# A change to a kernel

A Trainium2 kernel in raw Bass for eight cores. Each change is traced through the code before it is run; then its result is given, and at the end why.

## The inputs

From the reference program:

~~~python
kernel_name = 'mk_adaln_d1_jaxref_1024_0f520a'
def setup_inputs(seed: int = 0):
    np.random.seed(seed)
    _w = jnp.asarray
    def _L0_attn_setup():
        import math
        import jax, jax.numpy as jnp
        import numpy as np
        NUM_BUCKETS = 32
        MAX_DISTANCE = 128
        HEADS = 16
        D_MODEL = 1024
        SEQ = 1024
        BATCH = 4
        SCALE = (D_MODEL // HEADS) ** (-0.5)
        def _rel_pos_bucket_causal(seq_len):
            pos = jnp.arange(seq_len)
            n = jnp.maximum(pos[:, None] - pos[None, :], 0)
            max_exact = NUM_BUCKETS // 2
            val_large = max_exact + (jnp.log(jnp.maximum(n, 1).astype(jnp.float32) / max_exact) / math.log(MAX_DISTANCE / max_exact) * (NUM_BUCKETS - max_exact)).astype(jnp.int32)
            val_large = jnp.minimum(val_large, NUM_BUCKETS - 1)
            return jnp.where(n < max_exact, n, val_large)
        key = jax.random.key(seed)
        ks = jax.random.split(key, 6)
        s = 0.02
        return {'x': jax.random.normal(ks[0], (BATCH, SEQ, D_MODEL), jnp.float32), 'Wq': jax.random.normal(ks[1], (D_MODEL, D_MODEL), jnp.float32) * s, 'bq': jnp.zeros((D_MODEL,), jnp.float32), 'Wk': jax.random.normal(ks[2], (D_MODEL, D_MODEL), jnp.float32) * s, 'bk': jnp.zeros((D_MODEL,), jnp.float32), 'Wv': jax.random.normal(ks[3], (D_MODEL, D_MODEL), jnp.float32) * s, 'bv': jnp.zeros((D_MODEL,), jnp.float32), 'Wo': jax.random.normal(ks[4], (D_MODEL, D_MODEL), jnp.float32) * s, 'bo': jnp.zeros((D_MODEL,), jnp.float32), 'rel_emb': jax.random.normal(ks[5], (NUM_BUCKETS, HEADS), jnp.float32) * s}
    _L0_attn_in = _L0_attn_setup()
    def _L0_ffn_setup():
        import jax, jax.numpy as jnp
        import numpy as np
        IN_F = 1024
        OUT_F = 1024
        B, S = (8, 4096)
        def _pack_ternary(tern):
            enc = (tern + 1.0).astype(jnp.int32).reshape(-1)
            return (enc[0::4] | enc[1::4] << 2 | enc[2::4] << 4 | enc[3::4] << 6).astype(jnp.int32)
        key = jax.random.key(seed)
        kx, kw = jax.random.split(key)
        x = jax.random.normal(kx, (B, S, IN_F), dtype=jnp.float32)
        w = jax.random.normal(kw, (OUT_F, IN_F), dtype=jnp.float32) * 0.02
        scale = jnp.maximum(jnp.mean(jnp.abs(w)), 1e-05)
        wn = w / scale
        tern = jnp.sign(wn) * (jnp.abs(wn) > 0.5).astype(jnp.float32)
        packed = _pack_ternary(tern)
        bias = jnp.zeros((OUT_F,), dtype=jnp.float32)
        return {'x': x, 'packed_weight': packed, 'weight_scale': scale.reshape(1), 'bias': bias}
    _L0_ffn_in = _L0_ffn_setup()
    _L0_c = _w((lambda *s: np.random.randn(*s).astype(np.float32) * 0.05)(8, 1024))
    _L0_wmod = _w((lambda *s: np.random.randn(*s).astype(np.float32) * 0.05)(1024, 6 * 1024) * (1024 ** -0.5))
    _d = {
        "L0_attn_x": _L0_attn_in["x"],
        "L0_attn_Wq": _L0_attn_in["Wq"],
        "L0_attn_bq": _L0_attn_in["bq"],
        "L0_attn_Wk": _L0_attn_in["Wk"],
        "L0_attn_bk": _L0_attn_in["bk"],
        "L0_attn_Wv": _L0_attn_in["Wv"],
        "L0_attn_bv": _L0_attn_in["bv"],
        "L0_attn_Wo": _L0_attn_in["Wo"],
        "L0_attn_bo": _L0_attn_in["bo"],
        "L0_attn_rel_emb": _L0_attn_in["rel_emb"],
        "L0_ffn_packed_weight": _L0_ffn_in["packed_weight"],
        "L0_ffn_weight_scale": _L0_ffn_in["weight_scale"],
        "L0_ffn_bias": _L0_ffn_in["bias"],
        "L0_c": _L0_c,
        "L0_wmod": _L0_wmod,
    }
    _x0 = _d["L0_attn_x"]
    _d["L0_attn_x"] = jax.random.normal(jax.random.fold_in(jax.random.key(seed), 1), (8, 2048, 1024), dtype=_x0.dtype)
    del _x0
    return _d
~~~

## The kernel

This version passes the check below. Parts that the changes do not touch are left out, as marked.

~~~python
import math
from contextlib import ExitStack
import ml_dtypes
import numpy as np
import concourse.bass as bass
import concourse.mybir as mybir
from concourse.ap import AP
from concourse.bass_utils import run_bass_kernel_spmd
F32 = mybir.dt.float32
F32R = mybir.dt.float32r
BF16 = mybir.dt.bfloat16
F16 = mybir.dt.float16
# ... lines 13 to 16 left out
SEQ = 2048
D = 1024
NH = 16
NT = SEQ // 128
NCH = D // 128
NP = NH // 2
NQC = SEQ // 512
# ... lines 24 to 28 left out
MULTIPLY = (12, 14, 18, 24)
STEPS = [(qc, d, kt) for qc in range(NQC) for d in range(NP) for kt in range(4 * qc + 4)]
STEP_NO = {s: i for i, s in enumerate(STEPS)}
NEAR = [s for s in STEPS if s[2] - 4 * s[0] >= -1]
NEAR_NO = {s: i for i, s in enumerate(NEAR)}
PSUM_KINDS = ("T1", "K", "Q", "V", "O", "T2", "F", "MG", "WB", "SD")
def _blk(qc, d, which):
    return BLOCK_NO[which, max(qc, 1), d]
# ... lines 37 to 50 stand in the diff
            ("O", t + 3, 0), ("OE", t + 2, 0), ("OE", t + 2, 1), ("Z2", t + 1), ("QZ", t), ("O", t + 3, 1),
            ("H2", t + 1), ("T2", t), ("Z2", t + 2), ("QZ", t + 1), ("B", t), ("OE", t + 3, 0), ("OE", t + 3, 1),
            ("F", t, 0), ("F", t, 1), ("H2", t + 2), ("T2", t + 1), ("Z2", t + 3), ("B", t + 1), ("QZ", t + 2),
            ("F", t + 1, 0), ("F", t + 1, 1), ("H2", t + 3), ("T2", t + 2), ("B", t + 2), ("QZ", t + 3),
            ("F", t + 2, 0), ("F", t + 2, 1), ("B", t + 3), ("T2", t + 3), ("F", t + 3, 0), ("F", t + 3, 1)]
def _project(pr):
    more = [t for t in (2 * pr + 2, 2 * pr + 3) if t < NT]
# ... lines 58 to 115 stand in the diff
def _make_order():
    order = []
    blocks, loads = [], []
    def put_out(item):
        order.append(("out", item))
        if item[0] == "O" and item[2] == 1:
            order.append(("R2", item[1]))
        if item[0] == "F" and item[2] == 1:
            order.append(("ST", item[1]))
            if item[1] + 3 < NT - 1:
# ... lines 126 to 169 stand in the diff
            if item[0] == "Z1":
# ... lines 171 to 188 stand in the diff
    loads.clear()
    end = len(STEPS) - 1
    order += [("SU", end), ("NM", end)]
    for item in AFTER:
        order.append(item)
        if item[0] == "OE":
            put_out(("O", *item[1:]))
        elif item[0] == "RB":
            order.append(("NX", end))
        elif item[0] in PSUM_KINDS and item[0] != "O":
            put_out(item)
    return order
# ... lines 201 to 215 stand in the diff
HT_BY_A = [i[1] for i in ORDER if i[0] == "out" and i[1][0] == "T1" and i[1] not in HT_BY_V]
MG_READ = [2, 4, 6, 8, 9, 10, 11, 12]
PAIRS_BEFORE = {s: sum(1 for c, d, kt in STEPS[:s] if kt == 4 * c + 3) for s in range(len(STEPS))}
# ... lines 219 to 230 left out
def build_nc():
# ... lines 232 to 241 left out
    bqc_d = dt("bqc", [128, 8], F32, kind="ExternalInput")
    bkc_d = dt("bkc", [128, 8], F32, kind="ExternalInput")
# ... lines 244 to 256 left out
    def place(name, shape, dtp, offset):
        return nc.alloc_sbuf_tensor_at(name, shape, dtp, offset=offset)
    def sb(name, shape, dtp):
        size = {F32: 4, F32R: 4, I32: 4, BF16: 2, F16: 2}[dtp] * int(np.prod(shape[1:]))
        at = state["at"]
        state["at"] = at + -(-size // 32) * 32
        return place(name, shape, dtp, at), at
    with ExitStack() as ctx:
        sK, at_k = sb("sK", [128, NQC, NP, 512], BF16)
        sV, at_v = sb("sV", [128, NT, NH, 65], BF16)
        sQ0, at_q0 = sb("sQ0", [128, NP, 512], BF16)
        sQ1, _ = sb("sQ1", [128, NP, 512], BF16)
        sQ = [sQ0, sQ1]
        hT0, _ = sb("hT0", [128, NCH, 512], BF16)
        sz, _ = sb("sz", [128, 2, D], BF16)
        wv, _ = sb("wv_s", [128, 2, NCH, 512], BF16)
        wo, at_wo = sb("wo_s", [128, NCH, D], BF16)
# ... lines 274 to 280 stand in the diff
        q16, at_q = sb("q16", [128, D], F16)
# ... lines 282 to 290 stand in the diff
        srb, _ = sb("srb", [128, 2, 512], BF16)
        eye, _ = sb("eye_s", [128, 128], BF16)
        eyeh, _ = sb("eyeh_s", [128, 128], F16)
        sbqc, _ = sb("sbqc", [128, 8], F32)
        sbkc, _ = sb("sbkc", [128, 8], F32)
        sbvc, _ = sb("sbvc", [128, 8], F32)
        sccol, _ = sb("sccol", [128, 8], F32)
        ssil, _ = sb("ssil", [128, 8], F32)
        csil2, _ = sb("csil2", [128, 8, 2], F32R)
        a1c, _ = sb("a1c", [128, 16], F32)
        swsc, _ = sb("swsc", [128, 1], F32)
        pwr, _ = sb("pwr", [128, 1], F32)
        bv16, _ = sb("bv16", [128, 8], BF16)
        ones, _ = sb("ones", [1, 128], BF16)
        one2, _ = sb("one2", [1, 2], F32R)
        st6, _ = sb("st6", [128, 2, 2, 6], F32)
        st2, _ = sb("st2", [128, 2, 2], F32)
        rstd, _ = sb("rstd", [128, 2], F32)
        snm, _ = sb("snm", [128, 2], F32)
        st6b, _ = sb("st6b", [128, 2, 2, 6], F32)
        st2b, _ = sb("st2b", [128, 2, 2], F32)
        rstdb, _ = sb("rstdb", [128, 2], F32)
        snmb, _ = sb("snmb", [128, 2], F32)
        sam, _ = sb("sam", [128, 2], F32)
        srm, _ = sb("srm", [128, 2], F32)
        srs, _ = sb("srs", [128, 2], F32)
        skap, _ = sb("skap", [128, 4], F32)
# ... lines 318 to 323 left out
        ssr = place("ssr", [1, 2, 512], F32R, at_wqk)
# ... lines 325 to 345 left out
        p_o = ps("p_o", [128, 1024])
        p_f = [ps(f"p_f{i}", [128, 512]) for i in range(2)]
        def out_of(item, dtp=F32):
            b = BANK[item]
            n = 512 if dtp == F32 else 1024
            if b < 2:
                return p_f[b].bitcast(dtp)[:] if dtp != F32 else p_f[b][:]
            t = p_s[(b - 2) // 2]
            t = t.bitcast(dtp) if dtp != F32 else t
            return t[:, n * (b % 2):n * (b % 2) + n]
# ... lines 356 to 361 left out
        l_ccol, l_bqc, l_bkc, l_bvc, l_wsc = (sem(n) for n in ("l_ccol", "l_bqc", "l_bkc", "l_bvc", "l_wsc"))
# ... lines 363 to 365 left out
        l_wv0, l_wv1, l_bo, l_fb, l_pk, l_out = (sem(n) for n in ("l_wv0", "l_wv1", "l_bo", "l_fb", "l_pk", "l_out"))
# ... lines 367 to 370 left out
        l_wqk = [sem(f"l_wqk{i}") for i in range(12)]
        l_den, l_rec = sem("l_den"), sem("l_rec")
        l_rb = [sem(f"l_rb{i}") for i in range(2)]
        l_wst = [sem(f"l_wst{i}") for i in range(2)]
        t_tau, t_m1, t_ht, t_k, t_q, t_v = (sem(n) for n in ("t_tau", "t_m1", "t_ht", "t_k", "t_q", "t_v"))
        t_wb, t_s, t_pv, t_o, t_t2, t_f = (sem(n) for n in ("t_wb", "t_s", "t_pv", "t_o", "t_t2", "t_f"))
        t_mk, t_sd, t_rb = sem("t_mk"), sem("t_sd"), sem("t_rb")
        v_set, a_sil, a_tau, v_m1, v_ht, v_k, v_q, a_v = (
            sem(n) for n in ("v_set", "a_sil", "a_tau", "v_m1", "v_ht", "v_k", "v_q", "a_v"))
        v_bn1, v_st1, g_r1, a_z1, a_ht = (sem(n) for n in ("v_bn1", "v_st1", "g_r1", "a_z1", "a_ht"))
        a_p, v_p, a_sum, v_num, v_rec, v_nrm = (sem(n) for n in ("a_p", "v_p", "a_sum", "v_num", "v_rec", "v_nrm"))
        v_mg, v_gat, v_wo, v_un, v_wf, v_bo, v_ca, v_cb, v_one = (
# ... lines 383 to 388 left out
        def out_wait(e, g):
            if g[0] == "T1" and g in HT_BY_V:
                e.wait_ge(v_ht, 4 * (HT_BY_V.index(g) + 1))
            elif g[0] == "T1":
                e.wait_ge(a_ht, 4 * (HT_BY_A.index(g) + 1))
            elif g[0] == "K":
                e.wait_ge(v_k, NTH[g])
            elif g[0] == "Q":
                e.wait_ge(v_q, NTH[g])
            elif g[0] == "V":
                e.wait_ge(a_v, NTH[g])
            elif g[0] == "MG":
                e.wait_ge(v_mg, MG_READ[g[1]])
            elif g[0] == "WB":
                e.wait_ge(v_ca, NTH[g])
            elif g[0] == "SD":
                e.wait_ge(v_rec, 2 * NP * NQC - 1)
            elif g[0] == "O":
                e.wait_ge(v_o, NTH[g])
            elif g[0] == "T2" and g[1] < 12:
                e.wait_ge(v_qt, NTH[g])
            elif g[0] == "T2":
                e.wait_ge(a_qt, NTH[g] - 12)
            elif g[0] == "F":
                e.wait_ge(v_y, NTH[g])
        def columns_wait(e, pr):
            e.wait_ge(v_ht, 4 * sum(1 for g in HT_BY_V if g[1] <= pr))
            e.wait_ge(a_ht, 4 * sum(1 for g in HT_BY_A if g[1] <= pr))
# ... lines 417 to 426 left out
        def tensor(e):
            def bank(item, dtp=F32):
                if BANK[item] >= 2 and item[0] in ("O", "SD", "T2", "F"):
                    e.wait_ge(a_p, len(STEPS))
                if PREV[item] is not None:
                    out_wait(e, PREV[item])
                return out_of(item, dtp)
            e.wait_ge(l_rel, 16)
            e.wait_ge(l_oh, 16)
            e.matmul(p_o[0:16, 0:128], srel[:], soh[:], start=True, stop=True).then_inc(t_tau, 1)
            def first_columns(j):
                if j == 0:
                    e.wait_ge(v_set, 5)
                elif j == 4:
                    e.wait_ge(v_set, 6)
# ... lines 442 to 448 left out
            def transposes(pr, g):
                pb = bank(("T1", pr, g), BF16)
                e.wait_ge(a_z1, 2 * pr + 2)
                if pr == 0:
                    e.wait_ge(l_eye, 16)
                for ci in range(4):
                    for i in range(2):
# ... lines 456 to 484 stand in the diff
                        c = 2 * k + i
# ... lines 486 to 499 stand in the diff
                if kt == 0:
                    e.wait_ge(v_q, NTH[("Q", qc, d)])
                if kt % 4 == 0:
                    e.wait_ge(v_k, NTH[("K", kt // 4, d)])
                if s >= 2:
                    e.wait_ge(a_p, s - 1)
                else:
                    for g in GROUPS:
                        if BANK[g] >= 2 and ORDER.index(g) < FIRST_QK:
                            out_wait(e, g)
# ... lines 510 to 515 left out
            def weighted(s):
                qc, d, kt = STEPS[s]
                qoff = max(0, 128 * kt - 512 * qc)
                if STEPS[s] in NEAR_NO:
                    e.wait_ge(v_p, NEAR_NO[STEPS[s]] + 1)
                else:
                    e.wait_ge(a_p, s + 1)
                e.wait_ge(a_v, NTH[("V", kt, d // 4)])
                if s == 0:
                    e.wait_ge(v_set, 1)
                if STEPS[s] == (3, 0, 12):
                    e.wait_ge(v_one, 1)
                if kt == 0 and s:
# ... lines 529 to 549 stand in the diff
                    e.wait_ge(v_nrm, NP * NQC + 1)
                e.matmul(out_of(("O", t, half)), sQ[1][:, NCH - 1, 128 * (t % 4):128 * (t % 4 + 1)],
                         wo[:, NCH - 1, 512 * half:512 * (half + 1)], start=False, stop=True).then_inc(t_o, 1)
            def sums_by_rows():
                pb = bank(("SD",))
                e.wait_ge(a_sum, NP * NQC)
                e.wait_ge(v_set, 13)
# ... lines 557 to 560 left out
            def inverses_for_all():
                e.wait_ge(v_rec, 2 * NP * NQC)
                e.wait_ge(v_num, 2 * NP * NQC)
# ... lines 564 to 567 left out
            def transposed_integers(t):
                pb = bank(("T2", t), F16)
                e.wait_ge(a_q, t + 1)
                if t == 0:
                    e.wait_ge(l_eyeh, 16)
# ... lines 573 to 608 stand in the diff
                    sums_by_rows()
                elif item[0] == "RB":
# ... lines 611 to 618 stand in the diff
            e.memset(stau[:, 0:127], -1e30).then_inc(v_set, 1)
            e.memset(stau[:, 240:384], 0.0).then_inc(v_set, 1)
            e.wait_ge(a_sil, 1)
            e.tensor_copy(csil2[:], ssil[:].unsqueeze(2).to_broadcast([128, 8, 2])).then_inc(v_set, 1)
            e.wait_ge(t_tau, 1)
            e.tensor_copy(st5[:], p_o[0:16, 0:128]).then_inc(v_set, 1)
            e.wait_ge(v_set, 6)
            e.tensor_scalar(st5[:], st5[:], st5[:, 127:128], None, ALU.subtract).then_inc(v_set, 1)
            e.wait_ge(v_set, 7)
            e.tensor_copy(stau[:, 127:240], st5[:, 0:113]).then_inc(v_set, 1)
            e.wait_ge(a_tau, 1)
            e.tensor_copy(staub[:], stau[:]).then_inc(v_set, 1)
            e.tensor_copy(csilb[:], ssil[:].unsqueeze(2).to_broadcast([128, 8, 128])).then_inc(v_set, 1)
            e.memset(ones[:], 1.0).then_inc(v_set, 1)
            e.memset(sinv[0:1, 0:2], 1.0).then_inc(v_set, 1)
            e.wait_ge(v_set, 12)
            e.tensor_copy(one2[:], sinv[0:1, 0:2]).then_inc(v_set, 1)
# ... lines 636 to 650 left out
            def out_transposes(pr, g):
                qc = pr // 2
                pb = out_of(("T1", pr, g), BF16)
# ... lines 654 to 670 left out
                e.tensor_scalar(sK[:, qc, d, :], out_of(("K", qc, d)),
                                sbkc[:, d:d + 1], None, ALU.add).then_inc(v_k, 1)
# ... lines 673 to 678 left out
                e.tensor_scalar(sQ[qc % 2][:, d, :], out_of(("Q", qc, d)),
                                sbqc[:, d:d + 1], None, ALU.add).then_inc(v_q, 1)
            def out_rows(g):
                row, half = g // 2, g % 2
                pb = out_of(("MG", g))
# ... lines 684 to 739 left out
            def out_bias_row(half):
                e.wait_ge(t_wb, half + 1)
                e.wait_ge(v_bo, 1)
                e.tensor_add(cAr[:, 512 * half:512 * (half + 1)], out_of(("WB", half))[0:1, :],
                             brow[:, 512 * half:512 * (half + 1)]).then_inc(v_ca, 1)
            def last_ones():
                e.wait_ge(v_cb, 1)
                e.wait_ge(v_wf, 8)
                e.memset(sV[:, 12:16, :, 64:65], 1.0).then_inc(v_one, 1)
            def near(s):
                if STEPS[s] not in NEAR_NO:
                    return
                qc, d, kt = STEPS[s]
                if qc == 0 and kt == 0 and d in (0, 2):
                    e.wait_ge(l_E[d // 2], 16)
# ... lines 755 to 761 stand in the diff
                e.wait_ge(t_pv, s + 1)
                for hb in (0, 1):
                    o = 64 * hb
                    e.tensor_copy(sQ[qc % 2][o:o + 64, d, :], p_o[0:64, 512 * hb:512 * (hb + 1)]).then_inc(v_num, 1)
            def invert(s):
                n = PAIRS_BEFORE[s]
                e.wait_ge(l_den, 16 * (n + 1))
                e.reciprocal(sinv[:], sden[:]).then_inc(v_rec, 1)
# ... lines 770 to 773 left out
            def invert_last():
                n = NP * NQC - 1
                e.wait_ge(t_sd, 1)
                e.reciprocal(sinv[:], out_of(("SD",))[:, 0:16].rearrange("p (i o) -> p i o", o=2)[:, :, 0]).then_inc(v_rec, 1)
# ... lines 778 to 799 left out
                e.tensor_add(x, x, out_of(("O", t, half))).then_inc(v_o, 1)
# ... lines 801 to 838 left out
                e.tensor_scalar(qT[:, t % 2, :], out_of(("T2", t), F16),
                                float(ROUND), None, ALU.subtract).then_inc(v_qt, 1)
# ... lines 841 to 845 left out
                e.scalar_tensor_tensor(xr(t)[:, cols], out_of(("F", t, half)), skap[:, t % 4:t % 4 + 1], xr(t)[:, cols],
                                       ALU.mult, ALU.add).then_inc(v_y, 1)
# ... lines 848 to 895 left out
        def scalar(e):
            e.wait_ge(l_ccol, 16)
            e.activation(ssil[:], sccol[:], AF.Silu, bias=F0, scale=F1).then_inc(a_sil, 1)
            e.wait_ge(v_set, 8)
            e.activation(stau[:], stau[:], AF.Exp, bias=F0, scale=F1).then_inc(a_tau, 1)
            def exponentials(s):
# ... lines 902 to 910 stand in the diff
                n = PAIRS_BEFORE[s]
                e.wait_ge(t_pv, s + 1)
                if n == NP * NQC - 1:
                    e.wait_ge(t_k, NP * NQC)
# ... lines 915 to 921 stand in the diff
                if t >= 2:
                    e.wait_ge(t_ht, NTH[("T1", t // 2 - 1, 1)])
                e.activation(sz[:, t % 2, :], x1(t), AF.Identity, scale=rstd[:, t % 2:t % 2 + 1],
                             bias=snm[:, t % 2:t % 2 + 1]).then_inc(a_z1, 1)
            def out_transposes(pr):
                qc = pr // 2
                pb = out_of(("T1", pr, 1), BF16)
                e.wait_ge(t_ht, NTH[("T1", pr, 1)])
# ... lines 930 to 948 left out
            def out_values(t, half):
# ... lines 950 to 952 left out
                pb = out_of(("V", t, half)).rearrange("p (h c) -> p h c", c=64)
# ... lines 954 to 977 left out
        def gpsimd(e):
# ... lines 979 to 982 left out
            def load_block(n):
                which, _, d = BLOCKS[n]
# ... lines 985 to 995 left out
            def norm(t, stats, scale, shift, done, ready, free):
# ... lines 997 to 1006 left out
                e.tensor_scalar(shift[:, b], stats[:, t % 2, 0:1], scale[:, b], -1.0,
                                ALU.mult, ALU.mult).then_inc(done, 1)
            def next_block(which, qc, d):
                n = _blk(qc, d, which)
                after = [m for m in range(n + 1, len(BLOCKS)) if BLOCK_AT[m] == BLOCK_AT[n]][:1]
                for m in after:
                    e.wait_ge((t_k, t_q)[which], NTH[("KQ"[which], qc, d)])
# ... lines 1014 to 1022 left out
            for item in ORDER:
                if item[0] == "L1":
                    norm(item[1], st2, rstd, snm, g_r1, v_st1, a_z1)
                elif item[0] == "LD":
                    next_block("KQ".index(item[1]), *item[2:])
                elif item[0] == "LM":
                    for n in range(4):
# ... lines 1030 to 1042 stand in the diff
                e.dma_start(out=xr(t), in_=x_in[128 * t:128 * (t + 1), :]).then_inc(l_x2[t % 3 if t < NT - 1 else 3], 16)
            for t in range(4):
                load_x(t)
            e.dma_start(out=eye[:], in_=eye_d[:]).then_inc(l_eye, 16)
            e.wait_ge(v_set, 9)
# ... lines 1048 to 1050 left out
                    [heads.stop - heads.start, 128, 384])).then_inc(l_tau[i], 16)
            def load_table(i, heads):
                e.wait_ge(l_tau[i], 16)
# ... lines 1054 to 1061 stand in the diff
            load_table(0, slice(0, 4))
            load_x(6)
            load_x(7)
# ... lines 1065 to 1068 left out
            e.dma_start(out=swsc[:], in_=AP(wsc_d, 0, [[0, 128], [1, 1]])).then_inc(l_wsc, 16)
            def sums_to_columns(s):
                n = PAIRS_BEFORE[s]
# ... lines 1072 to 1078 stand in the diff
                if n >= 2:
                    e.wait_ge(l_rb[n % 2], 16 * (n // 2))
                e.dma_start(out=drec[n % 2].rearrange("h (p j) -> (h p) j", j=8), in_=srec[:]).then_inc(l_rec, 16)
            def inverses_to_all(s):
                n = PAIRS_BEFORE[s]
                e.wait_ge(l_rec, 16 * (n + 1))
                if n >= 2:
                    e.wait_ge(v_nrm, n - 1)
                e.dma_start(out=srb[:, n % 2, :],
                            in_=AP(drec, 1024 * (n % 2), [[512, 2], [0, 64], [1, 512]])).then_inc(l_rb[n % 2], 16)
            for item in ORDER:
# ... lines 1090 to 1093 left out
                elif item[0] == "Z1" and 6 <= item[1] < NT - 2:
                    t = item[1] + 2
                    e.wait_ge(a_z1, t - 1 if t >= 10 else t - 7)
# ... lines 1097 to 1108 stand in the diff
                elif item[0] == "WOF" and item[1] + 2 < NCH:
                    c = item[1] + 2
                    e.wait_ge(v_wo, c - 1)
                    e.dma_start(out=wst[:, c % 2, :], in_=wo_d[128 * c:128 * (c + 1), :]).then_inc(l_wst[c % 2], 16)
                elif item[0] == "X2":
# ... lines 1114 to 1116 left out
                    elif t == 2:
                        e.wait_ge(v_ca, 2)
                    elif t < NT - 1:
                        e.wait_ge(l_out, 16 * (t - 2))
                    else:
                        e.wait_ge(a_z1, NT - 1)
# ... lines 1123 to 1127 left out
            e.wait_ge(l_out, 16 * NT)
# ... lines 1129 to 1140 left out
def kernel(L0_attn_x, L0_attn_Wq, L0_attn_bq, L0_attn_Wk, L0_attn_bk,
# ... lines 1142 to 1149 left out
    blocks = [f32(w).T.reshape(8, 128, 8, 128).transpose(2, 1, 0, 3) for w in (L0_attn_Wk, L0_attn_Wq)]
# ... lines 1151 to 1156 left out
    late = wm[:, :, [2, 5, 4, 3]].reshape(4, 2, 128, 4, 2, 512)
# ... lines 1158 to 1174 left out
~~~

## The check

Each version is built for the chip and then run in the instruction-level simulator with its race detector on. The run must end, and the outputs must be finite and agree with the reference within bounds. A version can fail by a data race, a semaphore race, a deadlock, NaN or inf, wrong values, a read of memory that it has not written, or a refusal by the build. The simulator fills memory that was never written with NaN and refuses most reads of bytes that still belong to an earlier tile.

## Change 1, to the kernel above

~~~diff
--- before.py
+++ after.py
@@ -37,14 +37,13 @@
 def _feed_forward(qc, between):
     t = 4 * qc
     b = [list(x) for x in between]
-    return [("O", t, 0), ("O", t, 1), *b[0],
-            ("O", t + 1, 0), ("Z2", t), ("O", t + 1, 1), *b[1], ("H2", t),
-            ("O", t + 2, 0), ("Z2", t + 1), ("QZ", t), ("O", t + 2, 1), *b[2], ("H2", t + 1), ("B", t),
-            ("T2", t), ("Z2", t + 2), ("F", t, 0), ("QZ", t + 1), ("F", t, 1), ("H2", t + 2), ("B", t + 1), *b[3],
-            ("T2", t + 1), ("F", t + 1, 0), ("QZ", t + 2), ("F", t + 1, 1), ("B", t + 2), *b[4],
-            ("O", t + 3, 0), ("O", t + 3, 1), *b[5],
-            ("T2", t + 2), ("Z2", t + 3), ("F", t + 2, 0), ("F", t + 2, 1), ("H2", t + 3),
-            *b[6], ("QZ", t + 3), ("B", t + 3), *b[7], ("T2", t + 3), ("F", t + 3, 0), ("F", t + 3, 1)]
+    return [("O", t, 0), ("O", t, 1), *b[0], ("O", t + 1, 0), ("Z2", t), ("O", t + 1, 1), ("H2", t),
+            ("O", t + 2, 0), ("Z2", t + 1), ("QZ", t), ("O", t + 2, 1), ("H2", t + 1), ("B", t), *b[1],
+            ("T2", t), ("QZ", t + 1), ("Z2", t + 2), *b[2], ("H2", t + 2), ("B", t + 1),
+            ("T2", t + 1), ("F", t, 0), ("F", t, 1), ("QZ", t + 2), ("T2", t + 2), ("B", t + 2),
+            ("F", t + 1, 0), ("F", t + 1, 1), *b[3], ("O", t + 3, 0), ("O", t + 3, 1),
+            ("F", t + 2, 0), ("Z2", t + 3), ("F", t + 2, 1), ("H2", t + 3), *b[4], ("QZ", t + 3), *b[5],
+            ("T2", t + 3), ("B", t + 3), *b[6], ("F", t + 3, 0), ("F", t + 3, 1)]
 def _last_feed_forward(t):
     return [("O", t, 0), ("O", t, 1), ("SD",), ("O", t + 1, 0), ("RB",), ("O", t + 1, 1), ("O", t + 2, 0),
             ("OE", t, 0), ("OE", t, 1), ("O", t + 2, 1), ("OE", t + 1, 0), ("OE", t + 1, 1), ("Z2", t), ("H2", t),
@@ -58,58 +57,59 @@
     return [("T1", pr, 0), ("T1", pr, 1)] + [("L1", t) for t in more] + [("Z1", t) for t in more]
 def _values(t):
     return [("V", t, 0), ("V", t, 1)]
-COST = {"T1": 0.7, "K": 1.74, "Q": 1.74, "V": 1.74, "O": 1.74, "F": 1.74, "T2": 0.7, "MG": 2.0, "WB": 1.74}
-def _spread(seq, slots, first_weight):
-    hold = MULTIPLY[STEPS[slots[0]][0]]
+COST = {"T1": 0.6, "T2": 0.6}
+PARTS = 4
+def _parts(seq):
+    out = []
+    for item in seq:
+        if item[0] in COST:
+            out.append((item, COST[item[0]]))
+        elif item[0] in PSUM_KINDS:
+            out += [(("part", item, i), 0.435) for i in range(PARTS)]
+        else:
+            out.append((item, 0.0))
+    return out
+def _spread(seq, qc, first_weight):
+    slots = [s for s, step in enumerate(STEPS) if step[0] == qc and s % 2 == 0]
     weight = [first_weight if STEPS[s][2] == 0 else 1.0 for s in slots]
-    total = sum(COST.get(i[0], 0.0) for i in seq)
+    todo = _parts(seq)
+    total = sum(cost for _, cost in todo)
     out = {s: [] for s in slots}
-    todo = list(seq)
     done, upto = 0.0, 0.0
-    for i, (s, wt) in enumerate(zip(slots, weight)):
+    for s, wt in zip(slots, weight):
         upto += wt * total / sum(weight)
-        while todo and not (todo[0][0] == "O" and i <= hold) and done < upto - 0.5 * COST.get(todo[0][0], 0.0):
-            done += COST.get(todo[0][0], 0.0)
-            out[s].append(todo.pop(0))
-    out[slots[-1]] += todo
+        while todo and done < upto - 0.5 * todo[0][1]:
+            item, cost = todo[0]
+            if item[0] == "part" and item[1][0] == "O" and s - slots[0] <= MULTIPLY[qc]:
+                break
+            done += cost
+            out[s].append(todo.pop(0)[0])
+    out[slots[-1]] += [item for item, _ in todo]
     return out
 def _make_plan():
     before = [("L1", 0), ("L1", 1), ("Z1", 0), ("Z1", 1), ("M1", 0), ("M1", 1), ("M1", 2), ("M1", 3)] + _project(0)
     before += [("M1", 4), ("M1", 5), ("T1", 1, 0), ("T1", 1, 1), ("M1", 6), ("M1", 7)]
-    before += [("K", 0, 0), ("Q", 0, 0), ("L1", 4), ("L1", 5)] + [("V", t, 0) for t in range(4)]
-    before += [("Z1", 4), ("Z1", 5)]
-    slots = [[s for s, step in enumerate(STEPS) if step[0] == qc] for qc in range(NQC)]
-    w0 = [
-        [[("K", 0, 1), ("Q", 0, 1)], _project(2) + [("V", 0, 1)], [("V", 1, 1), ("V", 2, 1)], _project(3)],
-        [[("V", 3, 1), ("K", 0, 2)], [("Q", 0, 2), ("K", 1, 0)], [("Q", 1, 0), ("K", 1, 1)], [("Q", 1, 1)]],
-    ]
-    late = [("V", t, half) for t in range(4, 8) for half in (0, 1)]
-    for d in range(2, NP):
-        if d + 1 < NP:
-            w0.append([[("K", 1, d), ("K", 0, d + 1)], [("Q", 0, d + 1), ("Q", 1, d)], [late.pop(0)],
-                       [("MG", d - 2)] if d < 6 else [late.pop(0)]])
-        else:
-            w0.append([[("K", 1, d), late.pop(0)], [("Q", 1, d)], [], [("MG", d - 3)]])
-    w0[NP - 1][1] += late
-    fill = {slots[0][4 * d + i]: w0[d][i] for d in range(NP) for i in range(4)}
-    k2 = [("K", 2, d) for d in range(NP)]
-    q2 = [("Q", 2, d) for d in range(NP)]
+    before += [("K", 0, 0), ("Q", 0, 0)] + [("V", t, 0) for t in range(4)]
+    k0, q0, k1, q1, k2, q2, k3, q3 = ([(which, qc, d) for d in range(NP)] for qc in range(NQC) for which in "KQ")
+    v = [("V", t, half) for t in range(NT) for half in (0, 1)]
+    mg = [("MG", g) for g in range(8)]
+    seq = [k0[1], q0[1], ("L1", 4), ("L1", 5), ("Z1", 4), ("Z1", 5), k0[2], q0[2], v[1]] + _project(2)
+    seq += [k0[3], q0[3], v[3]] + _project(3) + [v[5], k0[4], q0[4], mg[0], v[7], k1[0], q1[0], k0[5], q0[5]]
+    seq += [k1[1], q1[1], mg[1], k1[2], q1[2], k0[6], q0[6], v[8], v[9], k1[3], q1[3], mg[2], k0[7], q0[7], v[10]]
+    seq += [k1[4], q1[4], v[11], mg[3], v[12], k1[5], q1[5], v[13], k1[6], q1[6], v[14], mg[4], k1[7], q1[7], v[15]]
+    fill = _spread(seq, 0, 1.0)
     wof = [("WOF", c) for c in range(NCH)]
-    seq = _project(4) + [("PK", 4)] + _values(8) + [("PK", 5), ("MG", 5), wof[0]] + _values(9) + [wof[1], ("PK", 6)]
-    seq += _project(5) + [wof[2], ("PK", 7), ("V", 10, 0), ("MG", 6), wof[3], ("V", 10, 1), ("BO",),
-                          ("V", 11, 0), wof[4], ("V", 11, 1), ("MG", 7), wof[5], k2[0], k2[1], wof[6], k2[2], wof[7]]
-    seq += [k2[3], ("WB", 0), ("PK", 0), ("WB", 1), ("PK", 1), ("FB",), ("X2", 0), ("X2", 1), ("X2", 2), k2[4],
-            ("PK", 2), k2[5], ("PK", 3), k2[6], ("ON",)]
-    seq += _feed_forward(0, [[k2[7]], [], [], [], [], q2[0:2], q2[2:4], q2[4:5]]) + q2[5:]
-    fill |= _spread(seq, slots[1], 2.5)
-    k3 = [("K", 3, d) for d in range(NP)]
-    q3 = [("Q", 3, d) for d in range(NP)]
-    seq = _project(6) + _values(12) + _project(7) + _values(13) + _values(14) + _values(15) + k3[:3]
-    seq += _feed_forward(1, [[], k3[3:4], [], [], k3[4:5], q3[0:1], q3[1:2], []]) + q3[2:4]
-    fill |= _spread(seq, slots[2], 3.0)
-    seq = q3[4:5] + k3[5:6] + q3[5:6] + k3[6:7]
-    seq += _feed_forward(2, [q3[6:7], [], k3[7:8], q3[7:8], [], [], [], []])
-    fill |= _spread(seq, slots[3], 5.0)
+    seq = _project(4) + [("PK", 4), v[16], v[17], ("PK", 5), mg[5], wof[0], v[18], wof[1], v[19], ("PK", 6)]
+    seq += _project(5) + [wof[2], ("PK", 7), v[20], mg[6], wof[3], v[21], ("BO",), wof[4], v[22], wof[5], v[23],
+                          mg[7], wof[6], k2[0], wof[7], k2[1], ("PK", 0), k2[2], ("PK", 1)]
+    seq += [("WB", 0), ("PK", 2), ("WB", 1), ("FB",), ("X2", 0), ("X2", 1), ("X2", 2), k2[3], ("PK", 3), ("ON",)]
+    seq += _feed_forward(0, [[k2[4]], [k2[5]], [k2[6]], [k2[7]], q2[0:2], q2[2:4], q2[4:5]]) + q2[5:]
+    fill |= _spread(seq, 1, 1.5)
+    seq = _project(6) + v[24:26] + _project(7) + v[26:32] + k3[:1]
+    seq += _feed_forward(1, [[], [k3[1]], [k3[2]], [k3[3]], [q3[0]], [q3[1]], [q3[2]]])
+    fill |= _spread(seq, 2, 2.0)
+    seq = [q3[3], k3[4], q3[4], k3[5], q3[5]] + _feed_forward(2, [[k3[6]], [q3[6]], [q3[7]], [k3[7]], [], [], []])
+    fill |= _spread(seq, 3, 2.0)
     after = _last_feed_forward(12)
     return before, fill, after
 BEFORE, FILL, AFTER = _make_plan()
@@ -126,44 +126,34 @@
                 loads.append(("X2", item[1] + 3))
             if item[1] == 9:
                 loads.append(("X2", NT - 1))
-    held = []
     for item in BEFORE:
         order.append(item)
-        if item[0] == "T1":
-            held.append(item)
-        elif item[0] == "M1" and item[1] % 4 == 3:
+        if item[0] == "M1" and item[1] % 4 == 3:
             order.append(("out", item))
-        elif item[0] in PSUM_KINDS:
+        elif item[0] in PSUM_KINDS and item[0] != "T1":
             put_out(item)
         if item == ("M1", 5):
             order.append(("LM",))
+        if item == ("T1", 1, 1):
+            put_out(("T1", 0, 0))
+            put_out(("T1", 1, 0))
         if item == ("M1", 7):
-            for t1 in sorted(held, key=lambda i: i[2]):
-                put_out(t1)
+            put_out(("T1", 0, 1))
+            put_out(("T1", 1, 1))
     late = []
     later = {}
     order += [("QK", 0), ("QK", 1)]
-    for s, (qc, d, kt) in enumerate(STEPS):
-        by_two = qc < NQC - 1
-        if not by_two and s + 2 < len(STEPS):
-            order.append(("QK", s + 2))
-        if s % 2 == 0 or not by_two:
-            order += [("EX", s), ("EM", s)]
+    for s in range(0, len(STEPS), 2):
+        qc, _, kt = STEPS[s]
+        order += [("EX", s), ("EM", s)]
         if kt == 0 and s:
             order += [("SU", s - 1), ("NM", s - 1)]
             later.setdefault(s + INVERT[qc], []).append(("NR", s - 1))
             later.setdefault(s + INVERT[qc] + 2, []).append(("NB", s - 1))
             later.setdefault(s + MULTIPLY[qc], []).append(("NX", s - 1))
-        if s % 2 == 0 and by_two:
-            order += [("EX", s + 1), ("EM", s + 1)]
-        for item in late:
-            if item[0] == "Z1":
-                order.append(item)
-            else:
-                put_out(item)
-        late = []
-        order += later.pop(s, [])
-        order += blocks + loads
+        order += [("EX", s + 1), ("EM", s + 1)]
+        order += late + later.pop(s, []) + later.pop(s + 1, []) + blocks + loads
+        late.clear()
         blocks.clear()
         loads.clear()
         for item in FILL[s]:
@@ -171,18 +161,13 @@
                 late.append(item)
                 continue
             order.append(item)
-            if item[0] in "KQ" and item[1] > 0:
-                blocks.append(("LD", *item))
-            if item[0] == "V" or item[0] == "T1" and item[2] == 1:
-                late.append(item)
+            if item[0] == "part" and item[2] == PARTS - 1:
+                put_out(item[1])
+                if item[1][0] in "KQ" and item[1][1] > 0:
+                    blocks.append(("LD", *item[1]))
             elif item[0] in PSUM_KINDS:
                 put_out(item)
-        if not by_two:
-            order.append(("PV", s))
-        elif s % 2:
-            order += [("QK", s + 1), ("QK", s + 2), ("PV", s - 1), ("PV", s)]
-    for item in late:
-        put_out(item)
+        order += [("QK", i) for i in (s + 2, s + 3) if i < len(STEPS)] + [("PV", s), ("PV", s + 1)]
     for s in sorted(later):
         order += later[s]
     order += blocks + loads
@@ -201,15 +186,16 @@
 ORDER = _make_order()
 FIRST_QK = ORDER.index(("QK", 0))
 LAST_PV = ORDER.index(("PV", len(STEPS) - 1))
-GROUPS = [i for i in ORDER if i[0] in PSUM_KINDS]
-BLOCK_NO = {("KQ".index(i[0]), *i[1:]): n for n, i in enumerate([i for i in ORDER if i[0] in "KQ" and i[1] > 0])}
+BEGIN = {i[1] if i[0] == "part" else i: n for n, i in enumerate(ORDER)
+         if i[0] in PSUM_KINDS or i[0] == "part" and i[2] == 0}
+GROUPS = list(BEGIN)
+BLOCK_NO = {("KQ".index(i[0]), *i[1:]): n for n, i in enumerate([g for g in GROUPS if g[0] in "KQ" and g[1] > 0])}
 BLOCKS = list(BLOCK_NO)
 BLOCK_AT = [n if n < 12 else n % 4 for n in range(len(BLOCKS))]
 BLOCK_USE = [BLOCK_AT[:n + 1].count(BLOCK_AT[n]) for n in range(len(BLOCKS))]
 BANK = {}
-for _i, _g in enumerate(ORDER):
-    if _g[0] in PSUM_KINDS:
-        BANK[_g] = len(BANK) % 6 if _i < FIRST_QK else len(BANK) % 2 if _i < LAST_PV else (len(BANK) - 1) % 6
+for _g, _i in BEGIN.items():
+    BANK[_g] = len(BANK) % 6 if _i < FIRST_QK else len(BANK) % 2 if _i < LAST_PV else (len(BANK) - 1) % 6
 PREV = {g: next((h for h in reversed(GROUPS[:n]) if BANK[h] == BANK[g]), None) for n, g in enumerate(GROUPS)}
 NTH = {g: sum(1 for h in GROUPS[:n + 1] if h[0] == g[0]) for n, g in enumerate(GROUPS)}
 HT_BY_V = [i[1] for i in ORDER if i[0] == "out" and i[1][0] == "T1" and (i[1][2] == 0 or i[1][1] == 1)]
@@ -274,7 +260,7 @@
         wf, at_wf = sb("wf_s", [128, NCH, D], BF16)
         wqk, at_wqk = sb("wqk_s", [128, 4, D], BF16)
         sE, _ = sb("sE", [128, NH, 240], BF16)
-        sP, _ = sb("sP", [128, 3, 2, 512], BF16)
+        sP, _ = sb("sP", [128, 4, 2, 512], BF16)
         sx, _ = sb("sx", [128, 2, D], F32)
         x2, at_x2 = sb("x2", [128, 3, D], F32)
         h2, at_h2 = sb("h2", [128, 2, D], BF16)
@@ -282,9 +268,10 @@
         qT, _ = sb("qT", [128, 2, D], BF16)
         a2r, at_r = sb("a2r", [128, D], BF16)
         b2r, _ = sb("b2r", [128, D], BF16)
-        cAr, _ = sb("cAr", [1, D], BF16)
         cBr, _ = sb("cBr", [128, D], BF16)
-        ssum, _ = sb("ssum", [1, 2, 512], F32)
+        rows4, at_rows = sb("rows", [128, 2, 512], F32)
+        ssum = rows4[64:65, :, :]
+        cAr = place("cAr", [1, D], BF16, at_rows)
         sden, _ = sb("sden", [128, 8], F32)
         sinv, _ = sb("sinv", [128, 8], F32)
         srec, _ = sb("srec", [128, 8], BF16)
@@ -456,29 +443,38 @@
                         m = e.transpose(pb[:, 256 * ci + 128 * i:256 * ci + 128 * (i + 1)],
                                         sz[:, i, 128 * (4 * g + ci):128 * (4 * g + ci + 1)], eye[:])
                 m.then_inc(t_ht, 1)
-            def keys_or_queries(which, qc, d):
-                pb = bank(("KQ"[which], qc, d))
+            def keys_or_queries(which, qc, d, first, end):
+                item = ("KQ"[which], qc, d)
                 n = _blk(qc, d, which)
-                e.wait_ge(l_wqk[BLOCK_AT[n]], 16 * BLOCK_USE[n])
-                columns_wait(e, 2 * qc + 1)
-                for c in range(NCH):
+                if first == 0:
+                    bank(item)
+                    e.wait_ge(l_wqk[BLOCK_AT[n]], 16 * BLOCK_USE[n])
+                    columns_wait(e, 2 * qc + 1)
+                pb = out_of(item)
+                for c in range(first, end):
                     m = e.matmul(pb, wblk[BLOCK_AT[n]][:, 128 * c:128 * (c + 1)], hT(qc)[:, c, :],
                                  start=(c == 0), stop=(c == NCH - 1))
-                m.then_inc((t_k, t_q)[which], 1)
-            def values(t, half):
-                pb = bank(("V", t, half))
-                columns_wait(e, t // 2)
-                if t == 0:
-                    e.wait_ge((l_wv0, l_wv1)[half], 16)
+                if end == NCH:
+                    m.then_inc((t_k, t_q)[which], 1)
+            def values(t, half, first, end):
+                if first == 0:
+                    bank(("V", t, half))
+                    columns_wait(e, t // 2)
+                    if t == 0:
+                        e.wait_ge((l_wv0, l_wv1)[half], 16)
+                pb = out_of(("V", t, half))
                 i = t % 4
-                for c in range(NCH):
+                for c in range(first, end):
                     m = e.matmul(pb, hT(t // 4)[:, c, 128 * i:128 * (i + 1)],
                                  wv[:, half, c, :], start=(c == 0), stop=(c == NCH - 1))
-                m.then_inc(t_v, 1)
-            def rows(g):
-                pb = bank(("MG", g))
-                e.wait_ge(v_set, 10)
-                for k in range(4):
+                if end == NCH:
+                    m.then_inc(t_v, 1)
+            def rows(g, first, end):
+                if first == 0:
+                    bank(("MG", g))
+                    e.wait_ge(v_set, 10)
+                pb = out_of(("MG", g))
+                for k in range(first // 2, end // 2):
                     n = 4 * g + k
                     e.wait_ge(l_wmb[n % 4], 16 * (n // 4 + 1))
                     for i in range(2):
@@ -486,14 +482,17 @@
                         m = e.matmul(pb, csilb[:, c, :], wmb[n % 4][:, 512 * i:512 * (i + 1)],
                                      start=(c == 0), stop=(c == NCH - 1))
                     m.then_inc(t_mk, 1)
-            def bias_row(half):
-                pb = bank(("WB", half))
-                e.wait_ge(v_set, 14)
-                e.wait_ge(v_wo, NCH)
-                for c in range(NCH):
+            def bias_row(half, first, end):
+                if first == 0:
+                    bank(("WB", half))
+                    e.wait_ge(v_set, 14)
+                    e.wait_ge(v_wo, NCH)
+                pb = out_of(("WB", half))
+                for c in range(first, end):
                     m = e.matmul(pb[0:1, :], bv16[:, c:c + 1], wo[:, c, 512 * half:512 * (half + 1)],
                                  start=(c == 0), stop=(c == NCH - 1))
-                m.then_inc(t_wb, 1)
+                if end == NCH:
+                    m.then_inc(t_wb, 1)
             def scores(s):
                 qc, d, kt = STEPS[s]
                 qoff = max(0, 128 * kt - 512 * qc)
@@ -529,21 +528,24 @@
                     e.wait_ge(v_num, 2 * PAIRS_BEFORE[s])
                     e.wait_ge(a_sum, PAIRS_BEFORE[s])
                 for hb in (0, 1):
-                    m = e.matmul(p_o[0:65, 512 * hb + qoff:512 * (hb + 1)], sV[:, kt, 2 * d + hb, :], sP[:, s % 3, hb, qoff:512],
+                    m = e.matmul(p_o[0:65, 512 * hb + qoff:512 * (hb + 1)], sV[:, kt, 2 * d + hb, :], sP[:, s % 4, hb, qoff:512],
                                  start=(kt == 0), stop=(kt == 4 * qc + 3))
                 m.then_inc(t_pv, 1)
-            def projected(t, half):
-                pb = bank(("O", t, half))
+            def projected(t, half, first, end):
                 qc = t // 4
-                if t == 0:
-                    e.wait_ge(v_ca, 2)
+                if first == 0:
+                    bank(("O", t, half))
+                    if t == 0:
+                        e.wait_ge(v_ca, 2)
+                    e.wait_ge(v_nrm, NP * qc + (NP if qc < 3 else NP - 1))
                 i = t % 4
-                e.matmul(pb, ones[:], cAr[0:1, 512 * half:512 * (half + 1)], start=True, stop=False)
-                e.wait_ge(v_nrm, NP * qc + (NP if qc < 3 else NP - 1))
-                for c in range(NCH if qc < 3 else NCH - 1):
+                pb = out_of(("O", t, half))
+                if first == 0:
+                    e.matmul(pb, ones[:], cAr[0:1, 512 * half:512 * (half + 1)], start=True, stop=False)
+                for c in range(first, end):
                     m = e.matmul(pb, sQ[qc % 2][:, c, 128 * i:128 * (i + 1)],
                                  wo[:, c, 512 * half:512 * (half + 1)], start=False, stop=(c == NCH - 1))
-                if qc < 3:
+                if end == NCH:
                     m.then_inc(t_o, 1)
             def projected_end(t, half):
                 if half == 0 and t == 12:
@@ -573,36 +575,44 @@
                 for c in range(NCH):
                     m = e.transpose(pb[:, 128 * c:128 * (c + 1)], q16[:, 128 * c:128 * (c + 1)], eyeh[:])
                 m.then_inc(t_t2, 1)
-            def ternary(t, half):
-                pb = bank(("F", t, half))
-                out_wait(e, ("T2", t))
-                if t == 0:
-                    e.wait_ge(v_wf, 8)
-                for c in range(NCH):
+            def ternary(t, half, first, end):
+                if first == 0:
+                    bank(("F", t, half))
+                    out_wait(e, ("T2", t))
+                    if t == 0:
+                        e.wait_ge(v_wf, 8)
+                pb = out_of(("F", t, half))
+                for c in range(first, end):
                     m = e.matmul(pb, qT[:, t % 2, 128 * c:128 * (c + 1)],
                                  wf[:, c, 512 * half:512 * (half + 1)], start=(c == 0), stop=(c == NCH - 1))
-                m.then_inc(t_f, 1)
+                if end == NCH:
+                    m.then_inc(t_f, 1)
+            def group(item, first=0, end=NCH):
+                if item[0] == "K":
+                    keys_or_queries(0, *item[1:], first, end)
+                elif item[0] == "Q":
+                    keys_or_queries(1, *item[1:], first, end)
+                elif item[0] == "V":
+                    values(*item[1:], first, end)
+                elif item[0] == "MG":
+                    rows(item[1], first, end)
+                elif item[0] == "WB":
+                    bias_row(item[1], first, end)
+                elif item[0] == "O":
+                    projected(*item[1:], first, end)
+                elif item[0] == "F":
+                    ternary(*item[1:], first, end)
             for item in ORDER:
-                if item[0] == "M1":
+                if item[0] == "part":
+                    group(item[1], 2 * item[2], 2 * item[2] + 2)
+                elif item[0] == "M1":
                     first_columns(item[1])
                 elif item[0] == "T1":
                     transposes(*item[1:])
-                elif item[0] == "K":
-                    keys_or_queries(0, *item[1:])
-                elif item[0] == "Q":
-                    keys_or_queries(1, *item[1:])
-                elif item[0] == "V":
-                    values(*item[1:])
-                elif item[0] == "MG":
-                    rows(item[1])
-                elif item[0] == "WB":
-                    bias_row(item[1])
                 elif item[0] == "QK":
                     scores(item[1])
                 elif item[0] == "PV":
                     weighted(item[1])
-                elif item[0] == "O":
-                    projected(*item[1:])
                 elif item[0] == "OE":
                     projected_end(*item[1:])
                 elif item[0] == "SD":
@@ -611,8 +621,10 @@
                     inverses_for_all()
                 elif item[0] == "T2":
                     transposed_integers(item[1])
-                elif item[0] == "F":
-                    ternary(*item[1:])
+                elif item[0] == "O":
+                    group(item, 0, NCH if item[1] < 12 else NCH - 1)
+                else:
+                    group(item)
         def vector(e):
             e.memset(sV[:, 0:12, :, 64:65], 1.0).then_inc(v_set, 1)
             e.memset(pwr[:], -0.5).then_inc(v_set, 1)
@@ -755,7 +767,7 @@
                 e.wait_ge(a_p, s + 1)
                 j = kt - 4 * qc
                 lo, width, skip = (128 * j, min(240, 512 - 128 * j), 0) if j >= 0 else (0, 112, 128)
-                e.tensor_mul(sP[:, s % 3, :, lo:lo + width], sP[:, s % 3, :, lo:lo + width],
+                e.tensor_mul(sP[:, s % 4, :, lo:lo + width], sP[:, s % 4, :, lo:lo + width],
                              sE[:, 2 * d:2 * d + 2, skip:skip + width]).then_inc(v_p, 1)
             def numerators(s):
                 qc, d, _ = STEPS[s]
@@ -902,9 +914,9 @@
                 qc, d, kt = STEPS[s]
                 qoff = max(0, 128 * kt - 512 * qc)
                 e.wait_ge(t_s, s + 1)
-                if s >= 3:
-                    e.wait_ge(t_pv, s - 2)
-                e.activation(sP[:, s % 3, :, qoff:512],
+                if s >= 4:
+                    e.wait_ge(t_pv, s - 3)
+                e.activation(sP[:, s % 4, :, qoff:512],
                              p_s[s % 2][:].rearrange("p (h j) -> p h j", h=2)[:, :, qoff:512],
                              AF.Exp, bias=EXPB, scale=F1).then_inc(a_p, 1)
             def sums(s):
@@ -915,7 +927,7 @@
                     e.wait_ge(t_q, NP * NQC)
                 elif n:
                     e.wait_ge(l_den, 16 * n)
-                e.activation(ssum[:] if n < NP * NQC - 1 else ssr[:], p_o[64:65, :].rearrange("p (h j) -> p h j", h=2),
+                e.activation(ssum if n < NP * NQC - 1 else ssr[:], p_o[64:65, :].rearrange("p (h j) -> p h j", h=2),
                              AF.Identity, bias=F0, scale=F1).then_inc(a_sum, 1)
             def rows1(t):
                 e.wait_ge(g_r1, 3 * t + 3)
@@ -1030,13 +1042,15 @@
                         load_rows(n)
                     for n in range(8, 12):
                         load_block(n)
-                elif item[0] == "MG":
-                    for n in range(4 * item[1] + 4, min(4 * item[1] + 8, 32)):
+                elif item[0] == "out" and item[1][0] == "MG":
+                    for n in range(4 * item[1][1] + 4, min(4 * item[1][1] + 8, 32)):
                         load_rows(n)
                 elif item[0] == "R2":
                     norm(item[1], st2b, rstdb, snmb, g_r2, v_st2, a_z2)
         def sync(e):
             e.dma_start(out=sccol[:], in_=ccol_d[:]).then_inc(l_ccol, 16)
+            e.dma_start(out=sbkc[:], in_=bkc_d[:]).then_inc(l_bkc, 16)
+            e.dma_start(out=sbqc[:], in_=bqc_d[:]).then_inc(l_bqc, 16)
             def load_x(t):
                 e.dma_start(out=x1(t), in_=x_in[128 * t:128 * (t + 1), :]).then_inc(l_xl[t % 8], 16)
             def load_x2(t):
@@ -1054,8 +1068,6 @@
                 e.dma_start(out=sE[:, heads, :], in_=AP(dtau, 128 * 384 * heads.start + 127, [
                     [383, 128], [128 * 384, heads.stop - heads.start], [1, 240]])).then_inc(l_E[i], 16)
             spread_table(0, slice(0, 4))
-            e.dma_start(out=sbkc[:], in_=bkc_d[:]).then_inc(l_bkc, 16)
-            e.dma_start(out=sbqc[:], in_=bqc_d[:]).then_inc(l_bqc, 16)
             e.wait_ge(t_m1, 6)
             load_x(4)
             load_x(5)
@@ -1072,7 +1084,7 @@
                 e.wait_ge(a_sum, n + 1)
                 if n:
                     e.wait_ge(v_rec, 2 * n - 1)
-                e.dma_start(out=sden[:], in_=ssum[:].rearrange("o h j -> o (h j)")).then_inc(l_den, 16)
+                e.dma_start(out=sden[:], in_=ssum.rearrange("o h j -> o (h j)")).then_inc(l_den, 16)
             def inverses_to_rows(s):
                 n = PAIRS_BEFORE[s]
                 e.wait_ge(v_rec, 2 * n + 2)
@@ -1097,12 +1109,12 @@
                     load_x(t)
                 elif item[0] == "NB":
                     inverses_to_all(item[1])
-                elif item == ("Q", 1, 0):
+                elif item == ("out", ("Q", 1, 0)):
                     e.wait_ge(t_m1, 8)
                     for c in (0, 1):
                         e.dma_start(out=wst[:, c, :], in_=wo_d[128 * c:128 * (c + 1), :]).then_inc(l_wst[c], 16)
                     e.dma_start(out=pk[:], in_=pk_d[:]).then_inc(l_pk, 16)
-                elif item == ("Q", 1, 2):
+                elif item == ("out", ("Q", 1, 2)):
                     e.wait_ge(a_z1, 6)
                     e.dma_start(out=brow[:], in_=bor_d[:]).then_inc(l_bo, 16)
                     e.dma_start(out=fbr[:], in_=AP(fbr_d, 0, [[0, 128], [1, D]])).then_inc(l_fb, 16)
~~~

### Trace

1. The hunks, in order.
 - `_feed_forward`: reorders O/Z2/H2/QZ/B/T2/F and takes seven `between` lists.
 - `_parts`, `_spread`: each K/Q/V/O/F/MG/WB group becomes four parts, placed in slots of two steps.
 - `_make_plan`: new fill sequences; L1/Z1 4 and 5 move into the fill.
 - `_make_order`: g=0 outputs of T1 come before M1 6; steps go in pairs for every qc; V and T1 outputs are immediate; LD follows the last part.
 - `BEGIN`, `GROUPS`, `BANK`: keyed by a group's first part.
 - `sP` has four slots; `ssum` is partition 64 of `rows`; `cAr` is partition 0 at the same offset.
 - Tensor functions take `first, end`; near/exponentials use `s % 4`.
 - MG reloads and two sync triggers move to `("out", ...)`; the bias loads move earlier.

2. Parts cover c = 0-1, 2-3, 4-5, 6-7. Start is only at c=0, stop at c=7, and the increment at `end == NCH`. `rows` with `range(first // 2, end // 2)` runs k=0,1,2,3, one `t_mk` each. The O bias matmul is under `first == 0`. In AFTER, O ends at 7 without an increment, and OE supplies c=7 and `t_o`. The counts balance.

3. Can an open group lose its accumulation? Parts of one group are adjacent in the sequence, and only QK (`p_s`) and PV (`p_o`) come between. The Trainium skill's PSUM page says `first_mm` clears only its own bank and quadrants. Main-phase groups use `p_f[0]` or `p_f[1]`; the next group in a bank waits through `PREV` at its first part. Closed by `BANK[_g] = ... len(BANK) % 2`.

4. Does `ORDER.index(g)` fail on a split group? `BANK[g] >= 2 and ...` short-circuits: split groups have bank 0 or 1, and groups with higher banks are whole items before QK or after the last PV. No exception.

5. sP: EX(4) reuses slot 0 and waits `t_pv >= 1`, which is PV(0). EX(100) waits 97, PV(96). The last, EX(319), waits 316, PV(315). `near` and `weighted` use the same slot. PE order is QK2, QK3, PV0, PV1, QK4, QK5: QK3 waits `a_p >= 2`, and EX(1) needs only QK1. No cycle, including in qc=3, which now also goes in pairs.

6. SBUF: sP gains 2048 bytes; the separate cAr loses 2048; ssum's 4096 becomes rows' 4096. Net zero. Does cAr collide with ssum? cAr is on partition 0 and ssum on 64, so the bytes are disjoint. The ACT copy now reads `p_o[64:65]` and writes partition 64. The DMA still moves 1024 floats into [128, 8].

7. Fill 0: 47 groups × 1.74 plus 4 × 0.6 is 84.2, over 16 slots 5.26 each. Slot s=0 takes K01, Q01, L1/Z1 4-5 and K02. QK(4) comes at the end of s=2, after K01/Q01. Z1 4-5 go through `late` to s=2. T1(2,·) needs `a_z1 >= 6`; is it in the same slot as those Z1 in the fill? That would block PE before the QK that lets ACT reach them. At s=2 the sum runs Q02 6.96, V 8.70, T1 9.3, 9.9: T1(2,·) lands at s=2, and ACT reaches Z1 there after EX(2), EX(3), whose QKs ended slot 0. At s=4 the sum reaches 15.12, then T1(3,0); Z1 6-7 are on ACT at s=4. Closed. V(3,1) is the 13th group, well before PV(16); Q(0,7) is the 31st, before QK(28) at s=26 (about 42 groups).

8. Weight blocks: block 12 (K(·,6)) goes to slot 0 after K(1,0). K(1,0) is group 14 and K(0,6) group 23, more than a slot apart, so the delayed LD is reached first. Q(2,4) needs slot 0 after Q(2,0): three Q groups and a T2 lie between, 5.82 against a largest slot of 3.46 in fill 1. In fill 3, Q(3,5) follows Q(3,3) by three groups with slots near 0.64. All have an LD in an earlier slot.

9. Late keys and queries in qc=3: Q(3,6) is about the 13th group (22.6 of 45.9 cost), while QK for d=6 comes at offset 94, around 34. K(3,7) starts near 35; it is needed at offset 124 of 128, near the end. O is held to offset 24, but the loop then catches up. Closed.

10. Feed-forward buffers. q16 is single: T2(t), QZ(t+1), T2(t+1), QZ(t+2), T2(t+2), in that order. qT is double: T2(t+2) follows both F(t) halves, and T2(t+3) follows F(t+1). Z2(t+2) follows QZ(t). B(t+2) now follows T2(t+2), but still precedes F(t+2); AFTER already has T2 before B. Q(2,·) comes only after all O(0..3). NX at s0+14 precedes O at s0+16 or later.

11. X2(t+3) is queued one slot after F(t,1). Can O(t+3)'s output wait on it in the same slot, blocking vector before the NR that sync needs first? Between stand T2(t+2), two F halves and `b[3]`: 4.08 at least, 5.82 with `b[3]`. The largest slots are 3.46, about 2.1 and 1.28. They never share a slot.

12. PK(0) now precedes WB(0) instead of following it. It still follows all MG and WOF. Does it overwrite `brow` or `fbr`? Their placements are left out, but X2(2) waits `v_ca, 2`, which points to x2 slot 2 for `brow`, away from wf. No printed line gives an overlap.

13. T1 outputs (0,0) and (1,0) now precede the output of M1 7 on vector. If that function waited for both halves of a1c, vector would block itself. The wait is left out. M1's output in two groups of four, with a1c 16 wide, fits chunks 0-3 first, and only g=0 moved. Output order, hence HT_BY_V, is unchanged: (0,0), (1,0), (1,1).

14. MG reloads at `("out", MG)` still precede the next MG. The sync triggers at out Q(1,0) and Q(1,2) have `t_m1 >= 8` and `a_z1 >= 6` met by earlier items. The earlier bias loads write buffers that nothing has read yet.

15. No printed line yields a fault. The main remaining risk is the self-block in step 13, then an unseen overlay in step 12. The riskiest new access shown, the fourth sP slot, is closed by `e.wait_ge(t_pv, s - 3)`. A pass is forecast.

Verdict before the run: it passes the check (chance of passing: 74 in 100).

### Result

The version passed the check. It also gave the right result on a Trainium2 chip.

## Why change 1 passed

A near version deadlocked:

~~~text
DeadlockException: Deadlock detected!
simulate(): machine quiescent with 5 timeline(s) still parked — deadlock:
  Core 0: DVE waits for PE, PE waits for DVE.
  Core 0: DVE is stuck at I-6500 (EventSemaphore, just before kernel.py:777): t_pv (Sem169) is 302 and must be >= 304. PE I-4583 (Matmult, kernel.py:531) would add 1, but comes 11 instructions after I-4572, where PE is stuck; 17 more instructions would add to it.
  Core 0: PE is stuck at I-4572 (EventSemaphore, just before kernel.py:511): v_q (Sem182) is 31 and must be >= 32. DVE I-6504 (TensorScalarPtr, kernel.py:691) would add 1, but comes 4 instructions after I-6500, where DVE is stuck.
[cut]
~~~

From that version to this one:

~~~diff
--- before.py
+++ after.py
@@ -109,5 +109,5 @@
     seq += _feed_forward(1, [[], [k3[1]], [k3[2]], [k3[3]], [q3[0]], [q3[1]], [q3[2]]])
     fill |= _spread(seq, 2, 2.0)
-    seq = [q3[3], k3[4], q3[4], k3[5], q3[5]] + _feed_forward(2, [[], [k3[6]], [q3[6]], [k3[7]], [q3[7]], [], []])
+    seq = [q3[3], k3[4], q3[4], k3[5], q3[5]] + _feed_forward(2, [[k3[6]], [q3[6]], [q3[7]], [k3[7]], [], [], []])
     fill |= _spread(seq, 3, 2.0)
     after = _last_feed_forward(12)
~~~

The place where the near version broke is Q(3,7) in the last fill. `scores` holds PE at QK(304), the first step of d=7, with `e.wait_ge(v_q, NTH[("Q", qc, d)])`, that is 32. The order ends pair 302 with QK(304), QK(305), PV(302), PV(303), and pair 304 then has NM(303), where DVE waits for `t_pv` 304. So Q(3,7)'s last part, and the output that follows it through `put_out`, must stand in pair 302 or earlier. This rule comes from the code.

Here `*b[2]` holds Q(3,7), so it ends at cost 24.96 of 45.9. At 0.6375 per unit weight its last part lands in pair 258.

The near version put it in `*b[4]`, after O(11) and both halves of F(10), ending at 41.82. Pair 302 reaches only 40.16, so the last part falls in pair 306. Its message fits: `v_q` 31 of 32 on PE, `t_pv` 302 of 304 on DVE, with the `v_q` increment four instructions behind the stuck DVE wait. By the line numbers in the diff, 777 is the copy in `numerators` and 511 lies in `scores`. With `e.wait_ge(t_pv, s + 1)` a count of 304 is NM(303), and `v_q` 32 is the count of Q(3,7), which `scores` waits for only at QK(304).

The line that keeps it right is `[[k3[6]], [q3[6]], [q3[7]], [k3[7]], [], [], []]`.

The trace in hindsight. Step 9 decided it, by testing late keys and queries against the steps that need them, but only for Q(3,6) and K(3,7). Q(3,7), the group on which the near version hung, was never placed, and "Closed" there left the real risk untested.

Step 9 is also false in "K(3,7) starts near 35": it starts at 33.12 and ends at 34.86, its last part in pair 288, before QK(316) at the end of pair 314.

Steps 12 and 13 rested on left-out lines, the placement of `brow` and the waits of the T1 output. The pass settles both for this run. Step 15 named the fourth `sP` slot as the riskiest access and missed the fill order.

To carry over. When filler work is spread by cost between pipeline steps, place every produced group against the step that first waits for it: its last part must come before that wait on its own engine, and its output before any wait of the output's engine for work that the blocked engine does after that wait.
